# Edge ranking: the slot look-up in bf16, with each running position split into a coarse and a fine part

A Trainium2 kernel in raw Bass, reviewed for correctness before it was run.

## The reference

~~~python
import numpy as np
import jax
import jax.numpy as jnp
def _softmax(x, axis=-1):
    return jax.nn.softmax(x, axis=axis)
def _gelu(x):
    return jax.nn.gelu(x, approximate=True)
def _silu(x):
    return jax.nn.silu(x)
def _sigmoid(x):
    return jax.nn.sigmoid(x)
def _layernorm(x, axis=-1, eps=1e-05):
    m = jnp.mean(x, axis=axis, keepdims=True)
    v = jnp.var(x, axis=axis, keepdims=True)
    return (x - m) / jnp.sqrt(v + eps)
def _scatter_add(tgt, idx, src, axis=0):
    return tgt.at[idx].add(src)
def _segment_sum(src, seg, n):
    return jax.ops.segment_sum(src, seg, n)
kernel_name = 'mk_gnn_preln_d4_gnn_r32_aa65f3'
def setup_inputs(seed: int=0):
    np.random.seed(seed)
    _w = jnp.asarray
    def _rec_inputs():
        import jax
        import jax.numpy as jnp
        _gk = jax.random.key(seed)
        x = -0.0006008 + 1.001 * jax.random.normal(jax.random.fold_in(_gk, 1), (3125, 256), jnp.float32)
        src = jax.random.randint(jax.random.fold_in(_gk, 2), (50000,), 0, 3125, jnp.int32)
        dst = jnp.minimum((3125 * jax.random.uniform(jax.random.fold_in(_gk, 3), (50000,)) ** 2.0).astype(jnp.int32), 99999)
        _o = jnp.argsort(dst, stable=True)
        src = src[_o]
        dst = dst[_o]
        edge_type_8 = jax.random.randint(jax.random.fold_in(_gk, 13), (50000,), 0, 8, jnp.int32)
        return (x, src, dst, edge_type_8)
    x, src, dst, edge_type_8 = _rec_inputs()
    def _L0_gnn_setup():
        import jax, jax.numpy as jnp
        import numpy as np
        LN_EPS = 1e-05
        def layer_norm(h, gamma, beta):
            mu = jnp.mean(h, axis=-1, keepdims=True)
            var = jnp.mean(jnp.square(h - mu), axis=-1, keepdims=True)
            return (h - mu) * jax.lax.rsqrt(var + LN_EPS) * gamma + beta
        def gcn_conv(x, src, dst, W, b, n_nodes):
            h = x @ W
            deg = jax.ops.segment_sum(jnp.ones_like(src, dtype=h.dtype), dst, num_segments=n_nodes)
            dinv = jax.lax.rsqrt(jnp.maximum(deg, 1.0))
            norm = dinv[src] * dinv[dst]
            msg = h[src] * norm[:, None]
            return jax.ops.segment_sum(msg, dst, num_segments=n_nodes) + b
        key = jax.random.key(seed)
        ks = jax.random.split(key, 8)
        N, E, Cin, Ch, Cout = (10000, 5000, 256, 512, 256)
        x = jax.random.normal(ks[0], (N, Cin), dtype=jnp.float32)
        edge_index = jax.random.randint(ks[1], (2, E), 0, N, dtype=jnp.int64)
        W1 = jax.random.normal(ks[2], (Cin, Ch), dtype=jnp.float32) * (1.0 / np.sqrt(Cin))
        b1 = jnp.zeros((Ch,), dtype=jnp.float32)
        gamma1 = jnp.ones((Ch,), dtype=jnp.float32)
        beta1 = jnp.zeros((Ch,), dtype=jnp.float32)
        W2 = jax.random.normal(ks[3], (Ch, Cout), dtype=jnp.float32) * (1.0 / np.sqrt(Ch))
        b2 = jnp.zeros((Cout,), dtype=jnp.float32)
        gamma2 = jnp.ones((Cout,), dtype=jnp.float32)
        beta2 = jnp.zeros((Cout,), dtype=jnp.float32)
        return {'x': x, 'edge_index': edge_index, 'W1': W1, 'b1': b1, 'gamma1': gamma1, 'beta1': beta1, 'W2': W2, 'b2': b2, 'gamma2': gamma2, 'beta2': beta2}
    _L0_gnn_all = _L0_gnn_setup()
    _L0_gnn_in = {k: v for k, v in _L0_gnn_all.items() if k in ('W1', 'b1', 'gamma1', 'beta1', 'W2', 'b2', 'gamma2', 'beta2')}
    del _L0_gnn_all
    def _L1_gnn_setup():
        import jax, jax.numpy as jnp
        import numpy as np
        key = jax.random.key(seed)
        k1, k2, k3 = jax.random.split(key, 3)
        N, E, D_IN, D_OUT = (3125, 100000, 256, 256)
        x = jax.random.normal(k1, (N, D_IN), dtype=jnp.float32)
        W = jax.random.normal(k2, (D_OUT, D_IN), dtype=jnp.float32) * (1.0 / np.sqrt(D_IN))
        edge_index = jax.random.randint(k3, (2, E), 0, N, dtype=jnp.int32)
        return {'x': x, 'W': W, 'edge_index': edge_index}
    _L1_gnn_all = _L1_gnn_setup()
    _L1_gnn_in = {k: v for k, v in _L1_gnn_all.items() if k in ('W',)}
    del _L1_gnn_all
    def _L2_gnn_setup():
        import jax, jax.numpy as jnp
        import numpy as np
        N_NODES = 50000
        N_EDGES = 12500
        G_DIM = 256
        H1 = 128
        H2 = 64
        HEADS = 4
        N_REL = 8
        BN_EPS = 1e-05
        LEAKY_SLOPE = 0.01
        def _rgcn(x, src, dst, edge_type, weight, root, bias):
            xw = jnp.einsum('nd,rdh->rnh', x, weight)
            m = xw[edge_type, src]
            N = x.shape[0]
            R = weight.shape[0]
            seg = dst * R + edge_type
            cnt = jax.ops.segment_sum(jnp.ones((m.shape[0],), m.dtype), seg, num_segments=N * R)
            m = m / jnp.maximum(cnt[seg], 1.0)[:, None]
            agg = jax.ops.segment_sum(m, dst, num_segments=N)
            return agg + x @ root + bias
        def _transformer_conv(x, src, dst, heads, wq, bq, wk, bk, wv, bv, wskip, bskip):
            N = x.shape[0]
            d = wq.shape[1] // heads
            q = (x @ wq + bq).reshape(N, heads, d)
            k = (x @ wk + bk).reshape(N, heads, d)
            v = (x @ wv + bv).reshape(N, heads, d)
            score = jnp.sum(q[dst] * k[src], axis=-1) / jnp.sqrt(jnp.asarray(d, x.dtype))
            smax = jax.ops.segment_max(score, dst, num_segments=N)
            smax = jnp.where(jnp.isfinite(smax), smax, 0.0)
            e = jnp.exp(score - jax.lax.stop_gradient(smax)[dst])
            den = jax.ops.segment_sum(e, dst, num_segments=N)
            alpha = e / jnp.maximum(den, 1e-16)[dst]
            out = jax.ops.segment_sum(alpha[:, :, None] * v[src], dst, num_segments=N)
            out = out.reshape(N, heads * d)
            return out + x @ wskip + bskip
        key = jax.random.key(seed)
        ks = jax.random.split(key, 16)
        HD = HEADS * H2
        return {'node_features': jax.random.normal(ks[0], (N_NODES, G_DIM), jnp.float32), 'edge_index': jax.random.randint(ks[1], (2, N_EDGES), 0, N_NODES, jnp.int64), 'edge_type': jax.random.randint(ks[2], (N_EDGES,), 0, N_REL, jnp.int64), 'heads': HEADS, 'rgcn_weight': jax.random.normal(ks[3], (N_REL, G_DIM, H1), jnp.float32) * 0.05, 'rgcn_root': jax.random.normal(ks[4], (G_DIM, H1), jnp.float32) * 0.05, 'rgcn_bias': jnp.zeros((H1,), jnp.float32), 'wq': jax.random.normal(ks[5], (H1, HD), jnp.float32) * 0.05, 'bq': jnp.zeros((HD,), jnp.float32), 'wk': jax.random.normal(ks[6], (H1, HD), jnp.float32) * 0.05, 'bk': jnp.zeros((HD,), jnp.float32), 'wv': jax.random.normal(ks[7], (H1, HD), jnp.float32) * 0.05, 'bv': jnp.zeros((HD,), jnp.float32), 'wskip': jax.random.normal(ks[8], (H1, HD), jnp.float32) * 0.05, 'bskip': jnp.zeros((HD,), jnp.float32), 'bn_gamma': jnp.ones((HD,), jnp.float32), 'bn_beta': jnp.zeros((HD,), jnp.float32)}
    _L2_gnn_all = _L2_gnn_setup()
    _L2_gnn_in = {k: v for k, v in _L2_gnn_all.items() if k in ('rgcn_weight', 'rgcn_root', 'rgcn_bias', 'wq', 'bq', 'wk', 'bk', 'wv', 'bv', 'wskip', 'bskip', 'bn_gamma', 'bn_beta')}
    del _L2_gnn_all
    def _L3_gnn_setup():
        import jax, jax.numpy as jnp
        import numpy as np
        N = 3125
        E = 50000
        IN_FEATS = 256
        OUT_FEATS = 256
        MAXK = 32
        def _maxk(x, k):
            _, idx = jax.lax.top_k(x, k)
            rows = jnp.arange(x.shape[0])[:, None]
            mask = jnp.zeros_like(x).at[rows, idx].set(1.0)
            return x * mask
        key = jax.random.key(seed)
        k1, k2, k3, k4, k5 = jax.random.split(key, 5)
        feat = jax.random.normal(k1, (N, IN_FEATS), dtype=jnp.float32)
        W_self = jax.random.normal(k2, (IN_FEATS, OUT_FEATS), dtype=jnp.float32) * (1.0 / np.sqrt(IN_FEATS))
        W_neigh = jax.random.normal(k3, (IN_FEATS, OUT_FEATS), dtype=jnp.float32) * (1.0 / np.sqrt(IN_FEATS))
        src = jax.random.randint(k4, (E,), 0, N, dtype=jnp.int64)
        dst = jax.random.randint(k5, (E,), 0, N, dtype=jnp.int64)
        return {'feat': feat, 'W_self': W_self, 'W_neigh': W_neigh, 'src': src, 'dst': dst}
    _L3_gnn_all = _L3_gnn_setup()
    _L3_gnn_in = {k: v for k, v in _L3_gnn_all.items() if k in ('W_self', 'W_neigh')}
    del _L3_gnn_all
    return {'x': x, 'src': src, 'dst': dst, 'edge_type_8': edge_type_8, 'L0_gnn_W1': _L0_gnn_in['W1'], 'L0_gnn_b1': _L0_gnn_in['b1'], 'L0_gnn_gamma1': _L0_gnn_in['gamma1'], 'L0_gnn_beta1': _L0_gnn_in['beta1'], 'L0_gnn_W2': _L0_gnn_in['W2'], 'L0_gnn_b2': _L0_gnn_in['b2'], 'L0_gnn_gamma2': _L0_gnn_in['gamma2'], 'L0_gnn_beta2': _L0_gnn_in['beta2'], 'L1_gnn_W': _L1_gnn_in['W'], 'L2_gnn_rgcn_weight': _L2_gnn_in['rgcn_weight'], 'L2_gnn_rgcn_root': _L2_gnn_in['rgcn_root'], 'L2_gnn_rgcn_bias': _L2_gnn_in['rgcn_bias'], 'L2_gnn_wq': _L2_gnn_in['wq'], 'L2_gnn_bq': _L2_gnn_in['bq'], 'L2_gnn_wk': _L2_gnn_in['wk'], 'L2_gnn_bk': _L2_gnn_in['bk'], 'L2_gnn_wv': _L2_gnn_in['wv'], 'L2_gnn_bv': _L2_gnn_in['bv'], 'L2_gnn_wskip': _L2_gnn_in['wskip'], 'L2_gnn_bskip': _L2_gnn_in['bskip'], 'L2_gnn_bn_gamma': _L2_gnn_in['bn_gamma'], 'L2_gnn_bn_beta': _L2_gnn_in['bn_beta'], 'L3_gnn_W_self': _L3_gnn_in['W_self'], 'L3_gnn_W_neigh': _L3_gnn_in['W_neigh']}
def reference(x, src, dst, edge_type_8, L0_gnn_W1, L0_gnn_b1, L0_gnn_gamma1, L0_gnn_beta1, L0_gnn_W2, L0_gnn_b2, L0_gnn_gamma2, L0_gnn_beta2, L1_gnn_W, L2_gnn_rgcn_weight, L2_gnn_rgcn_root, L2_gnn_rgcn_bias, L2_gnn_wq, L2_gnn_bq, L2_gnn_wk, L2_gnn_bk, L2_gnn_wv, L2_gnn_bv, L2_gnn_wskip, L2_gnn_bskip, L2_gnn_bn_gamma, L2_gnn_bn_beta, L3_gnn_W_self, L3_gnn_W_neigh):
    import jax
    import jax.numpy as jnp
    def _L0_gnn_ref(x, edge_index, W1, b1, gamma1, beta1, W2, b2, gamma2, beta2):
        import jax, jax.numpy as jnp
        import numpy as np
        LN_EPS = 1e-05
        def layer_norm(h, gamma, beta):
            mu = jnp.mean(h, axis=-1, keepdims=True)
            var = jnp.mean(jnp.square(h - mu), axis=-1, keepdims=True)
            return (h - mu) * jax.lax.rsqrt(var + LN_EPS) * gamma + beta
        def gcn_conv(x, src, dst, W, b, n_nodes):
            h = x @ W
            deg = jax.ops.segment_sum(jnp.ones_like(src, dtype=h.dtype), dst, num_segments=n_nodes)
            dinv = jax.lax.rsqrt(jnp.maximum(deg, 1.0))
            norm = dinv[src] * dinv[dst]
            msg = h[src] * norm[:, None]
            return jax.ops.segment_sum(msg, dst, num_segments=n_nodes) + b
        n = x.shape[0]
        loops = jnp.arange(n, dtype=edge_index.dtype)
        src = jnp.concatenate([edge_index[0], loops])
        dst = jnp.concatenate([edge_index[1], loops])
        h = gcn_conv(x, src, dst, W1, b1, n)
        h = jax.nn.relu(layer_norm(h, gamma1, beta1))
        g = gcn_conv(h, src, dst, W2, b2, n)
        g = jax.nn.relu(layer_norm(g, gamma2, beta2))
        return g
    def _L1_gnn_ref(x, W, edge_index):
        import jax, jax.numpy as jnp
        import numpy as np
        N = x.shape[0]
        loops = jnp.arange(N, dtype=edge_index.dtype)
        src = jnp.concatenate([edge_index[0], loops])
        dst = jnp.concatenate([edge_index[1], loops])
        deg = jax.ops.segment_sum(jnp.ones_like(src, dtype=x.dtype), src, num_segments=N)
        deg_rsqrt = jax.lax.rsqrt(deg)
        vals = deg_rsqrt[src] * deg_rsqrt[dst]
        h = x @ W.T
        msgs = vals[:, None] * h[dst]
        out = jax.ops.segment_sum(msgs, src, num_segments=N)
        return out
    def _L2_gnn_ref(node_features, edge_index, edge_type, heads, rgcn_weight, rgcn_root, rgcn_bias, wq, bq, wk, bk, wv, bv, wskip, bskip, bn_gamma, bn_beta):
        import jax, jax.numpy as jnp
        import numpy as np
        N_NODES = 50000
        N_EDGES = 12500
        G_DIM = 256
        H1 = 128
        H2 = 64
        HEADS = 4
        N_REL = 8
        BN_EPS = 1e-05
        LEAKY_SLOPE = 0.01
        def _rgcn(x, src, dst, edge_type, weight, root, bias):
            xw = jnp.einsum('nd,rdh->rnh', x, weight)
            m = xw[edge_type, src]
            N = x.shape[0]
            R = weight.shape[0]
            seg = dst * R + edge_type
            cnt = jax.ops.segment_sum(jnp.ones((m.shape[0],), m.dtype), seg, num_segments=N * R)
            m = m / jnp.maximum(cnt[seg], 1.0)[:, None]
            agg = jax.ops.segment_sum(m, dst, num_segments=N)
            return agg + x @ root + bias
        def _transformer_conv(x, src, dst, heads, wq, bq, wk, bk, wv, bv, wskip, bskip):
            N = x.shape[0]
            d = wq.shape[1] // heads
            q = (x @ wq + bq).reshape(N, heads, d)
            k = (x @ wk + bk).reshape(N, heads, d)
            v = (x @ wv + bv).reshape(N, heads, d)
            score = jnp.sum(q[dst] * k[src], axis=-1) / jnp.sqrt(jnp.asarray(d, x.dtype))
            smax = jax.ops.segment_max(score, dst, num_segments=N)
            smax = jnp.where(jnp.isfinite(smax), smax, 0.0)
            e = jnp.exp(score - jax.lax.stop_gradient(smax)[dst])
            den = jax.ops.segment_sum(e, dst, num_segments=N)
            alpha = e / jnp.maximum(den, 1e-16)[dst]
            out = jax.ops.segment_sum(alpha[:, :, None] * v[src], dst, num_segments=N)
            out = out.reshape(N, heads * d)
            return out + x @ wskip + bskip
        src, dst = (edge_index[0], edge_index[1])
        h = _rgcn(node_features, src, dst, edge_type, rgcn_weight, rgcn_root, rgcn_bias)
        out = _transformer_conv(h, src, dst, heads, wq, bq, wk, bk, wv, bv, wskip, bskip)
        mean = jnp.mean(out, axis=0)
        var = jnp.mean((out - mean) ** 2, axis=0)
        y = bn_gamma * (out - mean) * jax.lax.rsqrt(var + BN_EPS) + bn_beta
        return jnp.where(y >= 0, y, LEAKY_SLOPE * y)
    def _L3_gnn_ref(feat, W_self, W_neigh, src, dst):
        import jax, jax.numpy as jnp
        import numpy as np
        N = 3125
        E = 50000
        IN_FEATS = 256
        OUT_FEATS = 256
        MAXK = 32
        def _maxk(x, k):
            _, idx = jax.lax.top_k(x, k)
            rows = jnp.arange(x.shape[0])[:, None]
            mask = jnp.zeros_like(x).at[rows, idx].set(1.0)
            return x * mask
        n = feat.shape[0]
        h_self = feat @ W_self
        h_neigh = feat @ W_neigh
        h_sparse = _maxk(h_neigh, MAXK)
        msg = h_sparse[src]
        summed = jax.ops.segment_sum(msg, dst, num_segments=n)
        deg = jax.ops.segment_sum(jnp.ones((src.shape[0],), dtype=feat.dtype), dst, num_segments=n)
        neigh = summed / jnp.maximum(deg, 1.0)[:, None]
        return h_self + neigh
    edge_index = jnp.stack([src, dst])
    h = jnp.maximum(_layernorm(x, axis=-1), 0.0)
    x = x + _L0_gnn_ref(h, edge_index, L0_gnn_W1, L0_gnn_b1, L0_gnn_gamma1, L0_gnn_beta1, L0_gnn_W2, L0_gnn_b2, L0_gnn_gamma2, L0_gnn_beta2)
    h = jnp.maximum(_layernorm(x, axis=-1), 0.0)
    x = x + _L1_gnn_ref(h, L1_gnn_W, edge_index)
    h = jnp.maximum(_layernorm(x, axis=-1), 0.0)
    x = x + _L2_gnn_ref(h, edge_index, edge_type_8, 4, L2_gnn_rgcn_weight, L2_gnn_rgcn_root, L2_gnn_rgcn_bias, L2_gnn_wq, L2_gnn_bq, L2_gnn_wk, L2_gnn_bk, L2_gnn_wv, L2_gnn_bv, L2_gnn_wskip, L2_gnn_bskip, L2_gnn_bn_gamma, L2_gnn_bn_beta)
    h = jnp.maximum(_layernorm(x, axis=-1), 0.0)
    x = x + _L3_gnn_ref(h, L3_gnn_W_self, L3_gnn_W_neigh, src, dst)
    return x
_drawn_inputs = setup_inputs
def setup_inputs(seed=0):
    import zlib
    import numpy as np
    out = dict(_drawn_inputs(seed))
    spreads = {'L0_gnn_b1': (0.0, 0.1),
     'L0_gnn_gamma1': (1.0, 0.2),
     'L0_gnn_beta1': (0.0, 0.1),
     'L0_gnn_b2': (0.0, 0.1),
     'L0_gnn_gamma2': (1.0, 0.2),
     'L0_gnn_beta2': (0.0, 0.1),
     'L2_gnn_rgcn_bias': (0.0, 2.0),
     'L2_gnn_bq': (0.0, 0.8),
     'L2_gnn_bk': (0.0, 2.0),
     'L2_gnn_bv': (0.0, 2.0),
     'L2_gnn_bskip': (0.0, 2.0),
     'L2_gnn_bn_gamma': (1.0, 0.2),
     'L2_gnn_bn_beta': (0.0, 0.1)}
    factors = {}
    for name, (base, spread) in spreads.items():
        noise = np.random.default_rng([zlib.crc32(name.encode()), seed]).standard_normal(out[name].shape)
        drawn = base * np.exp(spread * noise) if base else spread * noise
        out[name] = jnp.asarray(drawn.astype(out[name].dtype))
    for name, factor in factors.items():
        out[name] = (out[name] * factor).astype(out[name].dtype)
    return out
~~~

## The kernel before

This version passed the check below.

Parts that the change does not touch are left out, as marked.

~~~python
from contextlib import ExitStack
import concourse.bass as bass
from concourse import mybir
P = 128
N = 3125
C = 256
E = 50000
NB = -(-N // P)
TAIL = N - (NB - 1) * P
NPAD = NB * P
EP = 125
EC = E // EP
QUAD = 4
NQ = 4
BODY = NQ * QUAD
HALF = BODY // 2
T = -(-((E + NB * (P - 1)) // P) // BODY) * BODY
TP = -(-((E + NB * NB * (P - 1)) // P) // 512) * 512
HEADS = 4
HD = C // HEADS
NREL = 8
H1 = 128
CW = 512
MAXK = 32
HCH = 20
RCH = 8
DEPTH = 4
AW = C + NREL
BIG = 2.0 ** 127
LN_EPS = 1e-5
BN_EPS = 1e-5
SLOPE = 0.01
F32 = mybir.dt.float32
BF16 = mybir.dt.bfloat16
I32 = mybir.dt.int32
U16 = mybir.dt.uint16
ALU = mybir.AluOpType
ACT = mybir.ActivationFunctionType
AX = mybir.AxisListType.X
DVE_ENGINE = mybir.EngineType.DVE
PE_ENGINE = mybir.EngineType.PE
class Chain:
    def __init__(self, eng, sem):
        self.eng, self.sem, self.n = eng, sem, 0
    def done(self, ins):
        self.n += 1
        ins.then_inc(self.sem, 1)
        self.eng.wait_ge(self.sem, self.n)
def hold(eng, sem, value, passed):
    eng.wait_ge(sem, value)
    eng.sem_inc(passed, 1)
def spread(ap, shape):
    return ap.unsqueeze(2).to_broadcast(shape)
def repeat(ap, shape):
    return ap.unsqueeze(1).to_broadcast(shape)
def block_numbers(nc, engine, table, first, n):
    _, regs = nc.values_load_multi_w_load_instructions(
        table[0:1, bass.ds(first, n)], engines=(engine,), min_val=0, max_val=NB - 1,
        skip_runtime_bounds_check_because="counts of blocks that start at or before a tile, less one")
    return regs
def onehots_of(dve, k, out, key, at, width):
    parts, groups = out.shape[0], out.shape[1]
    full = [parts, groups, width, QUAD]
    return dve.tensor_tensor(
        out, k.iota_q[0:parts, 0:width, :].unsqueeze(1).to_broadcast(full),
        key[:, bass.ds(at, groups * QUAD)].rearrange("p (g j) -> p g j", j=QUAD).unsqueeze(2).to_broadcast(full),
        ALU.is_equal)
class IndirectCount:
    def __init__(self, nc, ctx):
        self.sems = [ctx.enter_context(nc.semaphore(f"indirect{i}")) for i in range(NQ)]
        self.before = 0
    def after(self, bodies):
        return bodies * (16 * QUAD) + self.before
    def end(self, bodies):
        self.before += 16 * QUAD * bodies
class Order:
    def __init__(self, sb, dram):
        self.block = sb("dst_block", [1, T], I32)
        self.other = sb("dst_other", [P, T], I32)
        self.low = sb("dst_low", [P, T], F32)
        self.kind = sb("dst_kind", [P, T], F32)
        self.key = sb("dst_key", [P, T], F32)
        self.records = dram("dst_records", [P * T, 4], F32)
def rank_edges(nc, block, ctx, n, low_b, high_b, low_width, tiles_n, k, slot_i, tile_group, count, by_node, extra):
    def sb(name, shape, dt):
        return ctx.enter_context(nc.sbuf_tensor(f"{n}_{name}", shape, dt))
    def ps(name, shape, dt):
        return ctx.enter_context(nc.psum_tensor(f"{n}_{name}", shape, dt))
    def sem(name):
        return ctx.enter_context(nc.semaphore(f"{n}_{name}"))
    W = low_width
    is_low = sb("is_low", [EP, 2, HCH // QUAD, W, QUAD], BF16)
    is_high = sb("is_high", [EP, 2, HCH // QUAD, NB, QUAD], BF16)
    step_low, step_high = (
        t.rearrange("p s g w j -> p (s g) w j")[:, 0:DEPTH * RCH // QUAD].rearrange("p (s g) w j -> p s g w j", s=DEPTH)
        for t in (is_low[:, :, :, :, :], is_high[:, :, :, :, :]))
    seen = sb("seen", [W, NB, EC + 1], F32)
    going = sb("going", [W, NB, EC + 1], BF16)
    low_t = sb("low_t", [W, DEPTH, RCH, EP], F32)
    low_tb = sb("low_tb", [W, DEPTH, RCH, EP], BF16)
    before = sb("before", [W, DEPTH, RCH, NB], F32)
    same = sb("same", [EP, 2, RCH, EP], BF16)
    picked = sb("picked", [EP, 2, RCH, NB], F32)
    slot = sb("slot", [EP, EC], F32)
    part_i = sb("part_i", [EP, EC], I32)
    tile_i = sb("tile_i", [EP, EC], I32)
    part_f = sb("part_f", [EP, EC], F32)
    small_i = sb("small_i", [W, NB], I32)
    tiles = sb("tiles", [W, NB], F32)
    ends = sb("ends", [W, NB], F32)
    starts = sb("starts", [W, NB + 1], F32)
    groups_w = 1 if by_node else W
    starts_n = NB if by_node else NB + 1
    started = sb("started", [groups_w, starts_n, tiles_n], BF16)
    group_f = sb("group_f", [groups_w, tiles_n], F32)
    lefts = [sb(f"is_left{i}", [EP, 2, HCH // QUAD, P, QUAD], BF16) if e[0] is not low_b else is_low
             for i, e in enumerate(extra)]
    rights = [sb(f"is_right{i}", [EP, 2, HCH // QUAD, e[2], QUAD], BF16) for i, e in enumerate(extra)]
    nothing = sb("nothing", [P, 256], BF16)
    hist_ps = [ps(f"hist{s}", [P, 512], F32) for s in range(2)]
    turn_ps = [ps(f"turn{s}", [P, RCH, P], BF16) for s in range(2)]
    pair_ps = ps("pair", [EP, 2, 2, 512], F32)
    total_ps = hist_ps
    slot_ps = hist_ps
    extra_bank = [turn_ps[i][:, :, :].rearrange("p a b -> p (a b)").bitcast(F32) for i in range(len(extra))]
    (onehots, hist_done, hist_copied, passed_act, chain, totals_ready, totals_done, tiles_ready, prefix_ready,
     ranked_onehots, turned, turned_copied, paired, masked, looked_up, picked_done, ranks_done, nothing_ready,
     extra_taken, groups_ready, groups_done) = (sem(x) for x in (
         "onehots", "hist_done", "hist_copied", "passed_act", "chain", "totals_ready", "totals_done", "tiles_ready",
         "prefix_ready", "ranked_onehots", "turned", "turned_copied", "paired", "masked", "looked_up",
         "picked_done", "ranks_done", "nothing_ready", "extra_taken", "groups_ready", "groups_done"))
    def column(onehot, buffer, j):
        return onehot[:, buffer, j // QUAD, :, j % QUAD]
    steps = EC // RCH
    prologue, bodies = 1, (steps - 3) // DEPTH
    def each_step(eng, run):
        for r in range(prologue):
            run(r, r % DEPTH)
        with eng.Fori(0, bodies, 1) as it:
            for u in range(DEPTH):
                run(it * DEPTH + (prologue + u), (prologue + u) % DEPTH)
        for r in range(prologue + bodies * DEPTH, steps):
            run(r, r % DEPTH)
    def is_last(step, n):
        return isinstance(step, int) and step >= steps - n
    @block.vector
    def _(dve):
        ch = Chain(dve, chain)
        dve.sem_inc(hist_done, 2)
        dve.memset(nothing[:, :], 0.0).then_inc(nothing_ready, 1)
        with dve.Fori(0, EC // (2 * HCH), 1) as it:
            for s in range(2):
                at = it * (2 * HCH) + s * HCH
                dve.wait_ge(hist_done, it * 2 + s + 1)
                onehots_of(dve, k, is_low[:, s], low_b, at, W)
                for (left, right, width, _), l, r in zip(extra, lefts, rights):
                    if l is not is_low:
                        onehots_of(dve, k, l[:, s], left, at, P)
# ... lines 159 to 165 left out
        if by_node:
            dve.tensor_reduce(count[:, :], seen[:, :, 1:EC + 1], AX, ALU.add).then_inc(totals_ready, 1)
            dve.wait_ge(totals_done, 1)
            ch.done(dve.tensor_scalar(small_i[:, :], total_ps[1][0:W, 0:NB], float(P - 1), None, ALU.add))
        else:
            ch.done(dve.tensor_reduce(tiles[:, :], seen[:, :, 1:EC + 1], AX, ALU.add))
            ch.done(dve.tensor_scalar(small_i[:, :], tiles[:, :], float(P - 1), None, ALU.add))
        ch.done(dve.tensor_scalar(small_i[:, :], small_i[:, :], 7, None, ALU.logical_shift_right))
        if by_node:
            ch.done(dve.tensor_copy(tiles[:, :], small_i[:, :]))
            ch.done(dve.tensor_tensor_scan(ends[:, :], k.ones[0:W, 0:NB], tiles[:, :], 0.0, ALU.mult, ALU.add))
            ch.done(dve.tensor_tensor(starts[:, 0:NB], ends[:, :], tiles[:, :], ALU.subtract))
            ch.done(dve.scalar_tensor_tensor(seen[:, :, 0], starts[:, 0:NB], float(P), total_ps[0][0:W, 0:NB],
                                             ALU.mult, ALU.add))
        else:
            dve.tensor_copy(tiles[:, :], small_i[:, :]).then_inc(totals_ready, 1)
            dve.wait_ge(totals_done, 1)
            ch.done(dve.tensor_copy(tiles[:, :], total_ps[1][0:W, 0:NB]))
            ch.done(dve.tensor_tensor_scan(ends[:, :], k.ones[0:W, 0:NB], tiles[:, :], 0.0, ALU.mult, ALU.add))
            dve.tensor_copy(starts[:, NB:NB + 1], ends[:, NB - 1:NB])
            ch.done(dve.tensor_tensor(starts[:, 0:NB], ends[:, :], tiles[:, :], ALU.subtract))
            ch.done(dve.tensor_tensor(starts[:, 0:NB], starts[:, 0:NB], total_ps[0][0:W, 0:NB], ALU.add))
            ch.done(dve.tensor_scalar(seen[:, :, 0], starts[:, 0:NB], float(P), None, ALU.mult))
        flat = seen[:, :, :].rearrange("p h t -> p (h t)")
        dve.tensor_tensor_scan(flat, going[:, :, :].rearrange("p h t -> p (h t)"), flat, 0.0,
                               ALU.mult, ALU.add).then_inc(prefix_ready, 1)
        def compare(step, b):
            onehots_of(dve, k, step_low[:, b], low_b, step * RCH, W)
            onehots_of(dve, k, step_high[:, b], high_b, step * RCH, NB).then_inc(ranked_onehots, 1)
        def mask(step, b):
            dve.wait_ge(paired, step + 1)
            for q in range(2):
                last = dve.tensor_tensor(
                    same[:, b % 2, 4 * q:4 * q + 4],
                    pair_ps[:, b % 2, q, 0:4 * EP].rearrange("p (j e) -> p j e", j=4),
                    repeat(k.earlier[0:EP, 0:EP], [EP, 4, EP]), ALU.mult)
            last.then_inc(masked, 1)
        def pick(step, b):
            dve.wait_ge(looked_up, step + 1)
            dve.tensor_tensor(picked[:, b % 2].rearrange("p (g j) h -> p g j h", j=QUAD),
                              slot_ps[b % 2][0:EP, 0:RCH * NB].rearrange("p (g j h) -> p g j h", j=QUAD, h=NB),
                              step_high[:, b].rearrange("p g h j -> p g j h"), ALU.mult).then_inc(picked_done, 1)
        def total(step, b):
            dve.wait_ge(picked_done, step + 1)
            dve.tensor_reduce(slot[:, bass.ds(step * RCH, RCH)], picked[:, b % 2], AX, ALU.add).then_inc(ranks_done, 1)
        def run(step, b):
            if not is_last(step, 2):
                compare(step + 2, (b + 2) % DEPTH)
            if not (isinstance(step, int) and step == 0):
                pick(step - 1, (b - 1) % DEPTH)
            mask(step, b)
            if not (isinstance(step, int) and step == 0):
                total(step - 1, (b - 1) % DEPTH)
        compare(0, 0)
        compare(1, 1)
        each_step(dve, run)
        pick(steps - 1, (steps - 1) % DEPTH)
        total(steps - 1, (steps - 1) % DEPTH)
        dve.wait_ge(ranks_done, EC // RCH)
        ch.done(dve.tensor_copy(slot_i[:, :], slot[:, :]))
        dve.tensor_scalar(part_i[:, :], slot_i[:, :], P - 1, None, ALU.bitwise_and)
        ch.done(dve.tensor_scalar(tile_i[:, :], slot_i[:, :], 7, None, ALU.logical_shift_right))
        dve.tensor_copy(part_f[:, :], part_i[:, :])
        ch.done(dve.tensor_copy(slot[:, :], tile_i[:, :]))
        dve.scalar_tensor_tensor(slot_i[:, :], part_f[:, :], float(tiles_n), slot[:, :], ALU.mult, ALU.add)
        for h in range(starts_n):
            last = dve.tensor_scalar(started[:, h], k.iota_t[0:groups_w, 0:tiles_n], starts[0:groups_w, h:h + 1], None,
                                     ALU.is_ge)
        if by_node:
            ch.done(last)
            dve.tensor_reduce(group_f[:, :], started[:, :, :].rearrange("p h t -> p t h"), AX, ALU.add)\
               .then_inc(groups_ready, 1)
            dve.wait_ge(groups_ready, 1)
# ... lines 239 to 242 left out
        else:
            dve.wait_ge(groups_done, 1)
            for c in range(0, tiles_n, 512):
                dve.tensor_scalar(tile_group[:, c:c + 512], pair_ps[0:1, 0, c // 512, :], -1.0, float(NB * NB),
                                  ALU.add, ALU.min)
    @block.tensor
    def _(pe):
        pe.wait_ge(nothing_ready, 1)
        for bank in extra_bank:
            pe.matmul(bank[:, 0:256], nothing[:, 0:P], nothing[:, :], start=True, stop=False, skip_group_check=True)
        with pe.Fori(0, EC // (2 * HCH), 1) as it:
            for s in range(2):
                pe.wait_ge(onehots, it * 2 + s + 1)
                pe.wait_ge(hist_copied, it * 2 + s + 1)
                for j in range(HCH):
                    for (_, _, width, _), l, r, bank in zip(extra, lefts, rights, extra_bank):
                        pe.matmul(bank[:, 0:width], column(l, s, j), column(r, s, j), start=False, stop=False,
                                  skip_group_check=True)
                    last = pe.matmul(hist_ps[s][0:W, j * NB:(j + 1) * NB], column(is_low, s, j),
                                     column(is_high, s, j), start=True, stop=True)
                last.then_inc(hist_done, 1)
        pe.wait_ge(totals_ready, 1)
        of = count if by_node else tiles
        pe.matmul(total_ps[0][0:W, 0:NB], k.earlier[0:W, 0:W], of[:, :], start=True, stop=True)
        pe.matmul(total_ps[1][0:W, 0:NB], k.ones[0:W, 0:W], of[:, :], start=True, stop=True)\
          .then_inc(totals_done, 1)
        pe.wait_ge(prefix_ready, 1)
        if extra:
            pe.wait_ge(extra_taken, 1)
        def turn(step, b):
            pe.wait_ge(ranked_onehots, step + 1)
            for j in range(RCH):
                last = pe.transpose(turn_ps[b % 2][0:W, j, 0:EP], column(step_low, b, j), k.ident_b[0:EP, 0:EP])
            last.then_inc(turned, 1)
        def pair(step, b):
            pe.wait_ge(turned_copied, step + 1)
            for j in range(RCH):
                last = pe.matmul(pair_ps[:, b % 2, j // 4, j % 4 * EP:(j % 4 + 1) * EP], low_tb[:, b, j],
                                 low_tb[:, b, j], start=True, stop=True)
            last.then_inc(paired, 1)
        def look_up(step, b):
            pe.wait_ge(masked, step + 1)
            for j in range(RCH):
                out = slot_ps[b % 2][0:EP, j * NB:(j + 1) * NB]
                pe.matmul(out, low_t[:, b, j], before[:, b, j], start=True, stop=False)
                last = pe.matmul(out, same[:, b % 2, j], column(step_high, b, j), start=False, stop=True)
            last.then_inc(looked_up, 1)
        def run(step, b):
            if not (isinstance(step, int) and step == 0):
                look_up(step - 1, (b - 1) % DEPTH)
            pair(step, b)
            if not is_last(step, 2):
                turn(step + 2, (b + 2) % DEPTH)
        turn(0, 0)
        turn(1, 1)
        each_step(pe, run)
        look_up(steps - 1, (steps - 1) % DEPTH)
        if not by_node:
            pe.wait_ge(groups_ready, 1)
            for c in range(0, tiles_n, 512):
                for h in range(starts_n):
                    last = pe.matmul(pair_ps[0:1, 0, c // 512, :], k.one_b[0:W, :], started[:, h, c:c + 512],
                                     start=(h == 0), stop=(h == starts_n - 1))
            last.then_inc(groups_done, 1)
    @block.scalar
    def _(act):
        act.sem_inc(hist_copied, 2)
        act.activation(going[:, :, :].rearrange("p h t -> p (h t)"),
                       k.iota_t[0:W, 0:1].to_broadcast([W, NB * (EC + 1)]), ACT.Copy, bias=1.0, scale=0.0)\
           .then_inc(passed_act, 1)
        act.wait_ge(passed_act, 1)
        act.activation(going[:, :, 0], k.iota_t[0:W, 0:NB], ACT.Copy, scale=0.0)
        with act.Fori(0, EC // (2 * HCH), 1) as it:
            for s in range(2):
                hold(act, hist_done, it * 2 + s + 3, passed_act)
                act.copy(seen[:, :, bass.ds(it * (2 * HCH) + s * HCH + 1, HCH)],
                         hist_ps[s][0:W, 0:HCH * NB].rearrange("p (t h) -> p h t", t=HCH)).then_inc(hist_copied, 1)
        def copy(step, b):
            if isinstance(step, int):
                act.wait_ge(turned, step + 1)
            else:
                hold(act, turned, step + 1, passed_act)
            act.copy(before[:, b], seen[:, :, bass.ds(step * RCH, RCH)].rearrange("p h t -> p t h"))
            act.copy(low_tb[:, b], turn_ps[b % 2][0:W, :, 0:EP])
            act.copy(low_t[:, b], turn_ps[b % 2][0:W, :, 0:EP]).then_inc(turned_copied, 1)
        act.wait_ge(prefix_ready, 1)
        each_step(act, copy)
def scatter_records(nc, block, ctx, n, records, slot_i, record, moved):
    slots = ctx.enter_context(nc.sbuf_tensor(f"{n}_slots", [EP, NQ, QUAD], I32))
    rows = ctx.enter_context(nc.sbuf_tensor(f"{n}_rows", [EP, NQ, QUAD, record.shape[2]], record.dtype))
    staged = ctx.enter_context(nc.semaphore(f"{n}_staged"))
    written = moved.sems
    passed = ctx.enter_context(nc.semaphore(f"{n}_passed_pool"))
    bodies = EC // BODY
    @block.gpsimd
    def _(pool):
        def stage(it, i, first):
            at = it * BODY + i * QUAD
            if not first:
                hold(pool, written[i], moved.after(it), passed)
            pool.tensor_copy(slots[:, i], slot_i[:, bass.ds(at, QUAD)])
            pool.tensor_copy(rows[:, i], record[:, bass.ds(at, QUAD), :]).then_inc(staged, 1)
        def body(it, first):
            stage(it, 0, first)
            for i in range(NQ):
                if i + 1 < NQ:
                    stage(it, i + 1, first)
                hold(pool, staged, it * NQ + i + 1, passed)
                for j in range(QUAD):
                    pool.indirect_dma_start(records, bass.IndirectOffsetOnAxis(ap=slots[:, i, j:j + 1], axis=0),
                                            rows[:, i, j], None).then_inc(written[i], 16)
        body(0, True)
        with pool.Fori(1, bodies, 1) as it:
            body(it, False)
        for i in range(NQ):
            pool.wait_ge(written[i], moved.after(bodies))
    moved.end(bodies)
def fetch_records(nc, block, ctx, o):
    got = ctx.enter_context(nc.sbuf_tensor("dst_got", [P, T, 4], F32))
    fetched = ctx.enter_context(nc.semaphore("dst_fetched"))
# ... lines 363 to 372 left out
class Phase:
    def __init__(self, nc, ctx, name):
        self.nc, self.ctx, self.name = nc, ctx, name
    def sb(self, name, shape, dt=F32):
        return self.ctx.enter_context(self.nc.sbuf_tensor(f"{self.name}_{name}", shape, dt))
    def ps(self, name, shape, dt=F32):
        return self.ctx.enter_context(self.nc.psum_tensor(f"{self.name}_{name}", shape, dt))
    def sem(self, name):
        return self.ctx.enter_context(self.nc.semaphore(f"{self.name}_{name}"))
class Consts:
    pass
def make_consts(nc, ctx, sb):
    k = Consts()
    k.iota_t = sb("iota_t", [P, TP], F32)
    k.iota_q = sb("iota_q", [P, 2 * P, QUAD], BF16)
    k.ident = sb("ident", [P, P], F32)
# ... lines 389 to 391 left out
    k.earlier = sb("earlier", [P, P], F32)
    return k
class Keys:
    def __init__(self, nc, ctx):
        def sb(name, shape, dt):
            return ctx.enter_context(nc.sbuf_tensor(name, shape, dt))
# ... lines 398 to 403 left out
def setup(nc, ctx, k, e, A, records, pair_records):
    f = Phase(nc, ctx, "setup")
    iota_i = f.sb("iota_i", [P, TP], I32)
    filler = f.sb("filler", [P, T, 4])
    pair_filler = f.sb("pair_filler", [P, TP, 2], BF16)
    src_i, dst_i, kind_i, low_i, high_i = (f.sb(n, [EP, EC], I32) for n in ("src", "dst", "kind", "low", "high"))
    kind_f = f.sb("kind_f", [EP, EC])
    (loaded, pool_step, iota_ready, cleared, filler_ready, filled, step) = (f.sem(n) for n in (
        "loaded", "pool_step", "iota_ready", "cleared", "filler_ready", "filled", "step"))
    with nc.Block() as block:
# ... lines 414 to 424 left out
        def _(pool):
            pool.iota(iota_i[:, :], [[1, TP]], base=0, channel_multiplier=0).then_inc(iota_ready, 1)
            pool.memset(k.ones[:, :], 1.0)
            pool.memset(k.one_b[:, :], 1.0)
# ... lines 429 to 460 left out
def blocks(t, width=C):
    return t[:, 0:NB * width].rearrange("p (b c) -> p b c", b=NB)
def inverse_root(dve, ch, y, a, t):
    ch.done(dve.reciprocal(y, y))
# ... lines 465 to 468 left out
def degrees(nc, count_d, count_s, root_d, root_s, mean_d):
    with ExitStack() as ctx, nc.Block() as block:
# ... lines 471 to 476 left out
        def _(dve):
            ch = Chain(dve, step)
            dve.tensor_scalar(a[:, 0], count_d[:, :], 1.0, None, ALU.add)
            dve.tensor_scalar(a[:, 1], count_s[:, :], 1.0, None, ALU.add).then_inc(added, 1)
            ch.done(dve.tensor_scalar(mean_d[:, :], count_d[:, :], 1.0, None, ALU.max))
            ch.done(dve.reciprocal(mean_d[:, :], mean_d[:, :]))
            dve.wait_ge(rooted, 1)
# ... lines 484 to 490 left out
def norm_relu(nc, name, src, dst, width, scale=None, gamma=None, beta=None, add_to=None):
    with ExitStack() as ctx, nc.Block() as block:
# ... lines 493 to 503 left out
        def _(dve):
            ch = Chain(dve, step)
            ch.done(dve.tensor_reduce(mean[:, :], s3, AX, ALU.add))
            ch.done(dve.tensor_scalar(mean[:, :], mean[:, :], 1.0 / width, None, ALU.mult))
            dve.tensor_tensor(d3, s3, spread(mean[:, :], full), ALU.subtract).then_inc(centred, 1)
            dve.wait_ge(squared, 1)
            ch.done(dve.tensor_reduce(a[:, :], q3, AX, ALU.add))
            dve.tensor_scalar(a[:, :], a[:, :], 1.0 / width, LN_EPS, ALU.mult, ALU.add).then_inc(var_ready, 1)
            dve.wait_ge(rooted, 1)
            inverse_root(dve, ch, y[:, :], a[:, :], t[:, :])
            if gamma is None:
                if scale is not None:
                    ch.done(dve.tensor_tensor(y[:, :], y[:, :], scale[:, :], ALU.mult))
                ch.done(dve.scalar_tensor_tensor(d3, d3, 0.0, spread(y[:, :], full), ALU.max, ALU.mult))
                return
            ch.done(dve.tensor_tensor(d3, d3, spread(y[:, :], full), ALU.mult))
            ch.done(dve.tensor_tensor(d3, d3, repeat(gamma[:, :], full), ALU.mult))
            ch.done(dve.tensor_tensor(d3, d3, repeat(beta[:, :], full), ALU.add))
            if add_to is not None:
                ch.done(dve.scalar_tensor_tensor(blocks(add_to, width), d3, 0.0, blocks(add_to, width),
                                                 ALU.max, ALU.add))
            else:
                ch.done(dve.scalar_tensor_tensor(d3, d3, 0.0, spread(scale[:, :], full), ALU.max, ALU.mult))
        @block.scalar
        def _(act):
# ... lines 529 to 532 left out
DB = 5
def dense(nc, name, k, src, kc, nout, weight_loads, outs):
    with ExitStack() as ctx, nc.Block() as block:
# ... lines 536 to 549 left out
        def _(act):
            with act.Fori(0, NB // DB, 1) as it:
                act.copy(staged_rows[:, :, :].rearrange("p j c -> p (j c)"),
                         src[:, bass.ds(it * (DB * kc * P), DB * kc * P)]).then_inc(staged, 1)
                for j in range(DB):
                    act.wait_ge(turned, it * DB + j + 1)
                    act.copy(rows_t[:, j], turn[j % 2][:, :, :]).then_inc(turned_copied, 1)
        @block.tensor
        def _(pe):
# ... lines 559 to 578 left out
        def _(dve):
            dve.sem_inc(copied, 2)
            with dve.Fori(0, NB // DB, 1) as it:
                for j in range(DB):
                    hold(dve, product, it * DB + j + 1, passed_dve)
                    for c0, width, dst, bias in outs:
                        for a in range(c0, c0 + width, 512):
                            n = min(512, c0 + width - a)
                            to = dst[:, bass.ds((it * DB + j) * width + (a - c0), n)]
                            if bias is None:
                                last = dve.tensor_copy(to, prod[j % 2][:, a:a + n])
# ... lines 590 to 592 left out
def whole(weight):
    return lambda w: [(w[:, :, :], weight.rearrange("(k p) n -> p k n", p=P))]
def gather_rows(f, block, index, table, rows, width, landed, used):
    slots = f.sb("slots", [P, NQ, QUAD], I32)
# ... lines 597 to 599 left out
    def _(pool):
        with pool.Fori(0, T // BODY, 1) as it:
            def stage(i):
                hold(pool, used, it * BODY + (i + 1) * QUAD, passed)
                pool.tensor_copy(slots[:, i], index[:, bass.ds(it * BODY + i * QUAD, QUAD)]).then_inc(staged, 1)
            stage(0)
            for i in range(NQ):
                hold(pool, staged, it * NQ + i + 1, passed)
                for j in range(QUAD):
                    if j == 2 and i + 1 < NQ:
                        stage(i + 1)
                    pool.indirect_dma_start(rows[:, i * QUAD + j, 0:width], None, table,
                                            bass.IndirectOffsetOnAxis(ap=slots[:, i, j:j + 1], axis=0))\
                        .then_inc(landed[i], 16)
def select_matrix(dve, k, o, sel, it, s):
    return dve.tensor_tensor(sel[:, s * HALF:(s + 1) * HALF], repeat(k.iota_t[:, 0:P], [P, HALF, P]),
                             spread(o.low[:, bass.ds(it * BODY + s * HALF, HALF)], [P, HALF, P]), ALU.is_equal)
def select_kind(dve, k, o, out, it, s):
    return dve.tensor_tensor(out, repeat(k.iota_t[:, 0:NREL], [P, HALF, NREL]),
                             spread(o.kind[:, bass.ds(it * BODY + s * HALF, HALF)], [P, HALF, NREL]), ALU.is_equal)
def add_tiles(nc, dve, o, accs, width, bank, it, first, n, done, done_start, added, lead):
    regs = block_numbers(nc, DVE_ENGINE, o.block, it * BODY + first, n)
    for i in range(n):
        tile = it * BODY + first + i
        dve.wait_ge(done, tile + done_start + 1)
        dve.wait_ge(added, tile + lead - 1)
        to = accs[i % 2][:, bass.ds(regs[i] * width, width)]
        dve.tensor_tensor(to, bank(first + i)[:, 0:width], to, ALU.add).then_inc(added, 1)
STREAM = TP // 2
# ... lines 629 to 682 left out
CH = 5
def neighbour_sums(nc, name, k, adj_dram, g, acc, turned=False):
    with ExitStack() as ctx, nc.Block() as block:
        f = Phase(nc, ctx, name)
# ... lines 687 to 741 left out
        if turned:
            @block.scalar
            def _(act):
                with act.Fori(0, NB // DB, 1) as it:
                    for j in range(DB):
                        for c in range(chunks):
                            n = (it * DB + j) * chunks + c
                            act.wait_ge(flipped, n + 1)
                            act.copy(count_t[:, c], turn[c % 2][:, 0:CH]).then_inc(flipped_copied, 1)
        @block.vector
        def _(dve):
# ... lines 753 to 762 left out
def aggregate_kinds(nc, name, k, moved, o, index, table, share, accs):
    with ExitStack() as ctx, nc.Block() as block:
# ... lines 765 to 780 left out
        def _(dve):
            dve.sem_inc(added, 4)
            def weigh(it, i):
                n = it * NQ + i + 1
                quad = slice(i * QUAD, (i + 1) * QUAD)
                dve.wait_ge(shares, n)
                dve.tensor_tensor(part[:, quad], share_ps[i % 2][:, :, :], kinds[:, quad], ALU.mult).then_inc(parted, 1)
                dve.wait_ge(parted, n)
                dve.tensor_reduce(weight[:, quad], part[:, quad], AX, ALU.add).then_inc(weighed, 1)
                dve.wait_ge(weighed, n)
                dve.wait_ge(landed[i], moved.after(it + 1))
# ... lines 792 to 805 left out
        def _(act):
            with act.Fori(0, T // BODY, 1) as it:
                for i in range(NQ):
                    act.wait_ge(turned, it * NQ + i + 1)
                    act.copy(sel_t[:, i * QUAD:(i + 1) * QUAD], turn[i % 2][:, :, :]).then_inc(turned_copied, 1)
        @block.tensor
        def _(pe):
# ... lines 813 to 844 left out
def edge_scores(nc, name, k, moved, o, table_k, q, scores):
    with ExitStack() as ctx, nc.Block() as block:
# ... lines 847 to 858 left out
        def _(dve):
            dve.sem_inc(scored, BODY)
            with dve.Fori(0, T // BODY, 1) as it:
                for s in range(2):
                    select_matrix(dve, k, o, sel, it, s).then_inc(sel_ready, 1)
                for i in range(NQ):
# ... lines 865 to 871 left out
                    dve.tensor_reduce(scores[:, bass.ds(it * BODY + i * QUAD, QUAD), :],
                                      rows[:, i * QUAD:(i + 1) * QUAD].rearrange("p j (h d) -> p j h d", h=HEADS),
                                      AX, ALU.add).then_inc(scored, QUAD)
        @block.scalar
        def _(act):
            with act.Fori(0, T // BODY, 1) as it:
                for i in range(NQ):
                    act.wait_ge(turned, it * NQ + i + 1)
                    act.copy(sel_t[:, i % 2], turn[i % 2][:, :, :]).then_inc(sel_t_ready, 1)
        @block.tensor
        def _(pe):
# ... lines 883 to 899 left out
G = T * HEADS // P
LOW = 2.0 ** 126
def softmax_weights(nc, name, k, o, scores, ends_dram, carry_dram):
    with ExitStack() as ctx, nc.Block() as block:
# ... lines 904 to 944 left out
        def _(act):
# ... lines 946 to 951 left out
            act.wait_ge(ends_turned, 1)
            act.copy(ends_t[:, :], bank[0][0:4 * G, 0]).then_inc(ends_copied, 1)
            act.wait_ge(carry_turned, 1)
            act.copy(carry_t[:, :, :].rearrange("p a g -> p (a g)"), bank[1][:, 0, 0:2 * G]).then_inc(carry_copied, 1)
            act.wait_ge(below, 1)
            act.activation(st[:, :], tmp[:, :], ACT.Exp, scale=float(HD) ** -0.5).then_inc(weights, 1)
# ... lines 958 to 962 left out
        def _(dve):
# ... lines 964 to 998 left out
            for i, pen in enumerate((pen_f, pen_b)):
                ch.done(dve.tensor_tensor(grouped(pen), grouped(pen), spread(carry_t[:, i], [P, G, P]), ALU.add))
                ch.done(dve.tensor_tensor(tmp[:, :], tmp[:, :], pen[:, :], ALU.max))
            dve.tensor_tensor(tmp[:, :], st[:, :], tmp[:, :], ALU.subtract).then_inc(below, 1)
        @block.sync
        def _(sp):
# ... lines 1005 to 1014 left out
def mix_values(nc, name, k, moved, o, table_v, weights, accs):
    with ExitStack() as ctx, nc.Block() as block:
# ... lines 1017 to 1047 left out
        def _(act):
            with act.Fori(0, T // BODY, 1) as it:
                for i in range(NQ):
                    hold(act, tile_done, it * BODY + (i + 1) * QUAD, passed_act)
                    act.copy(rows[:, i * QUAD:(i + 1) * QUAD, C:width], weights_of(it, i)).then_inc(copied, 1)
        @block.tensor
        def _(pe):
# ... lines 1055 to 1066 left out
def keep_largest(nc, name, src, dst):
    with ExitStack() as ctx, nc.Block() as block:
# ... lines 1069 to 1084 left out
        def _(dve):
            with dve.Fori(0, NB // DB, 1) as it:
                hold(dve, staged, it + 1, passed_dve)
                for r in range(rounds):
                    for j in range(DB):
                        if r > 0:
                            hold(dve, struck, it * (rounds * DB) + (r - 1) * DB + j + 1, passed_dve)
                        dve.max(eight[:, j], left[:, j]).then_inc(found, 1)
                    for j in range(DB):
                        n = it * (rounds * DB) + r * DB + j + 1
# ... lines 1095 to 1101 left out
def batch_norm(nc, name, k, y, gamma, beta, x):
    with ExitStack() as ctx, nc.Block() as block:
# ... lines 1104 to 1125 left out
        def _(dve):
            ch = Chain(dve, step)
            dve.wait_ge(summed, 1)
            ch.done(dve.tensor_scalar(mean[:, :], sum_ps[0][:, :], 1.0 / N, None, ALU.mult))
            dve.tensor_tensor(y3, y3, repeat(mean[:, :], full), ALU.subtract).then_inc(centred, 1)
            dve.wait_ge(summed, 2)
            dve.tensor_scalar(a[:, :], sum_ps[1][:, :], 1.0 / N, BN_EPS, ALU.mult, ALU.add).then_inc(var_ready, 1)
# ... lines 1133 to 1184 left out
def build(nc, A, out):
    with ExitStack() as top:
        def sb(name, shape, dt=F32):
            return top.enter_context(nc.sbuf_tensor(name, shape, dt))
        def dram(name, shape, dt=F32):
            return nc.dram_tensor(name, shape, dt, kind="Internal").ap()
# ... lines 1191 to 1206 left out
        with ExitStack() as ctx:
            pair_block = ctx.enter_context(nc.sbuf_tensor("pair_block", [1, TP], I32))
            places = ctx.enter_context(nc.sbuf_tensor("places", [P, 2, TP], BF16))
# ... lines 1210 to 1218 left out
            with ExitStack() as c:
                places_in = c.enter_context(nc.sbuf_tensor("places_in", [P, TP, 2], BF16))
# ... lines 1221 to 1223 left out
            with ExitStack() as c:
                adj = c.enter_context(nc.sbuf_tensor("adj", [P, NB * NPAD + P], U16))
# ... lines 1226 to 1389 left out
_INS = ['x', 'src', 'dst', 'edge_type_8', 'L0_gnn_W1', 'L0_gnn_b1', 'L0_gnn_gamma1', 'L0_gnn_beta1', 'L0_gnn_W2',
# ... lines 1391 to 1393 left out
def kernel(**inputs):
# ... lines 1395 to 1400 left out
    for name in _INS:
# ... lines 1402 to 1406 left out
        A[name] = nc.dram_tensor(f"in_{name}", a.shape, _mybir.dt.from_np(a.dtype), kind="ExternalInput").ap()
    out = nc.dram_tensor("out", (N, C), F32, kind="ExternalOutput").ap()
# ... lines 1409 to 1412 left out
~~~

## The change

The look-up of each edge's slot used fp32 matmuls, because a running position can reach 131072 and bf16 cannot hold it. The change splits every position into a multiple of 512 and a remainder of at most 256 in magnitude, both of which bf16 holds exactly. One bf16 matmul per column then fetches both parts side by side, and the count of earlier equal edges is added to the fine part. The vector engine masks both parts with the high one-hot and sums them back into one slot number, and the separate fp32 copy of the turned one-hots goes away.

~~~diff
--- before.py
+++ after.py
@@ -24,8 +24,10 @@
 MAXK = 32
 HCH = 20
 RCH = 8
 DEPTH = 4
+ROUND_512 = 1.5 * 2.0 ** 32
+assert P * max(T, TP) <= 256 * 512
 AW = C + NREL
 BIG = 2.0 ** 127
 LN_EPS = 1e-5
 BN_EPS = 1e-5
@@ -95,13 +97,12 @@
         t.rearrange("p s g w j -> p (s g) w j")[:, 0:DEPTH * RCH // QUAD].rearrange("p (s g) w j -> p s g w j", s=DEPTH)
         for t in (is_low[:, :, :, :, :], is_high[:, :, :, :, :]))
     seen = sb("seen", [W, NB, EC + 1], F32)
     going = sb("going", [W, NB, EC + 1], BF16)
-    low_t = sb("low_t", [W, DEPTH, RCH, EP], F32)
-    low_tb = sb("low_tb", [W, DEPTH, RCH, EP], BF16)
-    before = sb("before", [W, DEPTH, RCH, NB], F32)
+    low_t = sb("low_t", [W, DEPTH, RCH, EP], BF16)
+    before = sb("before", [W, DEPTH, RCH, 2, NB], BF16)
     same = sb("same", [EP, 2, RCH, EP], BF16)
-    picked = sb("picked", [EP, 2, RCH, NB], F32)
+    picked = sb("picked", [EP, 2, RCH, 2, NB], F32)
     slot = sb("slot", [EP, EC], F32)
     part_i = sb("part_i", [EP, EC], I32)
     tile_i = sb("tile_i", [EP, EC], I32)
     part_f = sb("part_f", [EP, EC], F32)
@@ -130,8 +131,10 @@
          "prefix_ready", "ranked_onehots", "turned", "turned_copied", "paired", "masked", "looked_up",
          "picked_done", "ranks_done", "nothing_ready", "extra_taken", "groups_ready", "groups_done"))
     def column(onehot, buffer, j):
         return onehot[:, buffer, j // QUAD, :, j % QUAD]
+    def slots_by_high(b):
+        return slot_ps[b % 2][0:EP, 0:RCH * 2 * NB].rearrange("p (j a h) -> p j a h", a=2, h=NB)
     steps = EC // RCH
     prologue, bodies = 1, (steps - 3) // DEPTH
     def each_step(eng, run):
         for r in range(prologue):
@@ -186,10 +189,12 @@
             ch.done(dve.tensor_tensor(starts[:, 0:NB], ends[:, :], tiles[:, :], ALU.subtract))
             ch.done(dve.tensor_tensor(starts[:, 0:NB], starts[:, 0:NB], total_ps[0][0:W, 0:NB], ALU.add))
             ch.done(dve.tensor_scalar(seen[:, :, 0], starts[:, 0:NB], float(P), None, ALU.mult))
         flat = seen[:, :, :].rearrange("p h t -> p (h t)")
-        dve.tensor_tensor_scan(flat, going[:, :, :].rearrange("p h t -> p (h t)"), flat, 0.0,
-                               ALU.mult, ALU.add).then_inc(prefix_ready, 1)
+        coarse = going[:, :, :].rearrange("p h t -> p (h t)")
+        ch.done(dve.tensor_tensor_scan(flat, coarse, flat, 0.0, ALU.mult, ALU.add))
+        ch.done(dve.tensor_scalar(coarse, flat, ROUND_512, ROUND_512, ALU.add, ALU.subtract))
+        dve.tensor_tensor(flat, flat, coarse, ALU.subtract).then_inc(prefix_ready, 1)
         def compare(step, b):
             onehots_of(dve, k, step_low[:, b], low_b, step * RCH, W)
             onehots_of(dve, k, step_high[:, b], high_b, step * RCH, NB).then_inc(ranked_onehots, 1)
         def mask(step, b):
@@ -201,14 +206,18 @@
                     repeat(k.earlier[0:EP, 0:EP], [EP, 4, EP]), ALU.mult)
             last.then_inc(masked, 1)
         def pick(step, b):
             dve.wait_ge(looked_up, step + 1)
-            dve.tensor_tensor(picked[:, b % 2].rearrange("p (g j) h -> p g j h", j=QUAD),
-                              slot_ps[b % 2][0:EP, 0:RCH * NB].rearrange("p (g j h) -> p g j h", j=QUAD, h=NB),
-                              step_high[:, b].rearrange("p g h j -> p g j h"), ALU.mult).then_inc(picked_done, 1)
+            for g in range(RCH // QUAD):
+                last = dve.tensor_tensor(
+                    picked[:, b % 2, g * QUAD:(g + 1) * QUAD],
+                    slots_by_high(b)[:, g * QUAD:(g + 1) * QUAD],
+                    step_high[:, b, g].rearrange("p h j -> p j h").unsqueeze(2).to_broadcast([EP, QUAD, 2, NB]), ALU.mult)
+            last.then_inc(picked_done, 1)
         def total(step, b):
             dve.wait_ge(picked_done, step + 1)
-            dve.tensor_reduce(slot[:, bass.ds(step * RCH, RCH)], picked[:, b % 2], AX, ALU.add).then_inc(ranks_done, 1)
+            dve.tensor_reduce(slot[:, bass.ds(step * RCH, RCH)], picked[:, b % 2].rearrange("p j a h -> p j (a h)"),
+                              AX, ALU.add).then_inc(ranks_done, 1)
         def run(step, b):
             if not is_last(step, 2):
                 compare(step + 2, (b + 2) % DEPTH)
             if not (isinstance(step, int) and step == 0):
@@ -276,17 +285,17 @@
             last.then_inc(turned, 1)
         def pair(step, b):
             pe.wait_ge(turned_copied, step + 1)
             for j in range(RCH):
-                last = pe.matmul(pair_ps[:, b % 2, j // 4, j % 4 * EP:(j % 4 + 1) * EP], low_tb[:, b, j],
-                                 low_tb[:, b, j], start=True, stop=True)
+                last = pe.matmul(pair_ps[:, b % 2, j // 4, j % 4 * EP:(j % 4 + 1) * EP], low_t[:, b, j],
+                                 low_t[:, b, j], start=True, stop=True)
             last.then_inc(paired, 1)
         def look_up(step, b):
             pe.wait_ge(masked, step + 1)
             for j in range(RCH):
-                out = slot_ps[b % 2][0:EP, j * NB:(j + 1) * NB]
-                pe.matmul(out, low_t[:, b, j], before[:, b, j], start=True, stop=False)
-                last = pe.matmul(out, same[:, b % 2, j], column(step_high, b, j), start=False, stop=True)
+                pe.matmul(slots_by_high(b)[:, j], low_t[:, b, j], before[:, b, j], start=True, stop=False)
+                last = pe.matmul(slots_by_high(b)[:, j, 0], same[:, b % 2, j], column(step_high, b, j),
+                                 start=False, stop=True)
             last.then_inc(looked_up, 1)
         def run(step, b):
             if not (isinstance(step, int) and step == 0):
                 look_up(step - 1, (b - 1) % DEPTH)
@@ -321,10 +330,10 @@
             if isinstance(step, int):
                 act.wait_ge(turned, step + 1)
             else:
                 hold(act, turned, step + 1, passed_act)
-            act.copy(before[:, b], seen[:, :, bass.ds(step * RCH, RCH)].rearrange("p h t -> p t h"))
-            act.copy(low_tb[:, b], turn_ps[b % 2][0:W, :, 0:EP])
+            for part, t in enumerate((seen, going)):
+                act.copy(before[:, b, :, part], t[:, :, bass.ds(step * RCH, RCH)].rearrange("p h t -> p t h"))
             act.copy(low_t[:, b], turn_ps[b % 2][0:W, :, 0:EP]).then_inc(turned_copied, 1)
         act.wait_ge(prefix_ready, 1)
         each_step(act, copy)
 def scatter_records(nc, block, ctx, n, records, slot_i, record, moved):
~~~

## The check

The check is the build for the chip, then a run in the instruction-level simulator with its race detector on. The run must end, and the outputs must be finite and agree with the reference within bounds. The ways it can end:

A. it passes
B. a data race: two accesses to the same memory (SBUF, PSUM or DRAM) that nothing orders, a PSUM bank conflict among them
C. a semaphore race: a wait that different increments can meet, or an increment or clear that is not ordered with a wait and can change what the wait sees
D. deadlock or hang: instructions wait on each other for ever, whether the build finds the cycle, the simulator stops, or the run times out
E. NaN or inf turns up in an output or on the way
F. wrong values: finite, but they differ from the reference by more than the check allows
G. a read of memory that was never written or still holds another tile's data, or an access out of bounds
H. the build refuses the kernel: no space, an operand or instruction that the hardware rules do not allow, or a check of the builder such as low-precision accumulation
I. the chip stops the program with an error

## The review, before the run

**Numerics of the split.** `T` is 416 and `TP` is 1024, so positions are at most 131072 and `assert P * max(T, TP) <= 256 * 512` holds with equality. `ROUND_512` lies in [2^32, 2^33), where fp32 spacing is 512, so add then subtract yields the nearest multiple of 512. That is a factor of at most 256, exact in bf16. The remainder is an integer in [-256, 256], also exact. If the intermediate were kept wider than fp32, the bf16 write would itself round to within 256, and the later subtraction would still leave an exact remainder. One-hot products and fp32 sums below 2^24 are exact, so slots equal the old ones.

**`going` reused for the coarse part.** The scan reads it, `ch.done` waits, `tensor_scalar` overwrites it, `ch.done` waits again, and the subtraction carries `prefix_ready`. ACT runs `act.wait_ge(prefix_ready, 1)` before its first copy. Each call has its own `going`, and nothing later needs the 0/1 mask. ACT's initial writes were already ordered before the scan.

**`before` and `low_t`.** ACT writes both parts of `before`, then `low_t` with `turned_copied`, one increment per step as before. PE waits for it in `pair(step)`, ahead of `look_up(step)`. Buffer reuse is at distance 4: `look_up(step-4)` runs in PE's `run(step-3)`, ahead of `turn(step)` in `run(step-2)`, whose `turned` gates the new copy. Both parts are fully written, so there are no unwritten reads.

**`slot_ps`.** The used width is 8·2·25 = 400 fp32 of a 512-column bank. `look_up(step)` waits on `masked`, and `mask(step)` follows `pick(step-1)` on DVE, so the bank read by `pick(step-2)` is free.

**`picked`.** There are two instructions with one increment on the last, the same form as `mask`. `total` waits on `picked_done`. `total(step-2)` precedes `mask(step)` in DVE order, and `pick(step)` waits for `looked_up`, which `look_up(step)` raises after its wait for `masked`. Counts of `looked_up`, `picked_done` and `ranks_done` stay at one per step, with 50 steps.

**Shapes.** `slots_by_high(b)[:, j]` is [125, 2, 25] against `before[:, b, j]` as [W, 2, 25], both operands bf16. In `pick`, each operand has three free dims (4, 2, 25); the one-hot has strides 1, 0, 4. `onehots_of` already uses three free dims, and the loop over `g` avoids a fourth. Only one input is in PSUM. The reduction is [125, 8, 50] to [125, 8]. ACT's strided bf16 outputs start on 2-byte multiples.

**Space.** `low_t` plus `low_tb` falls from 24000 to 8000 bytes per partition, `before` stays at 3200, and `picked` grows from 1600 to 3200. SBUF use falls and the bank count is unchanged.

**Least trusted: the accumulation group.** The first matmul has `start=True, stop=False` over 50 columns. The second has `stop=True` over only the first 25, so the coarse columns see a start and no stop of their own.

By the Trainium skill's "PSUM — Partial Sum Buffer", start clears written-bits over the whole bank in the touched quadrants, and `last_mm` has no observable effect. The second matmul therefore adds to the fine columns and leaves the coarse ones intact. The next `j` clears bits but not data, after both matmuls of the earlier `j` are done.

What remains is a tool check: `skip_group_check=True` elsewhere shows that group bookkeeping exists. Kept per bank and quadrant, the second matmul closes the group, since it covers the same partitions and bank. Kept per column, the next start or the DVE read could be refused. The code shown does not settle which, but the hardware's own unit is the zero region.

Chances: A 79%, B 3%, C 1%, D 1%, E 1%, F 4%, G 3%, H 7%, I 1%.

Forecast: A.

## The result

The version passed the check.

## Which parts matter

Each of these was run through the same check:

- the change without its part at lines 205 to 210 (from `dve.tensor_tensor(picked[:, b % 2].rearrange("p (g j) h -> p g j h", j`) of the kernel before: was refused by the build ("ValueError: Input dims and shape must have the same length. input_dims = [["p"], ["g", "j"], ["h"]], input_shape = [125, 8, 2, 25] /   line 226, in _: each_step(dve, run) /   line 144, in each_step: run(it * DEPTH + (prologue + u), (prologue + u) % DEPTH)")

## Why

**The split is exact.** `T` is 416 and `TP` is 1024. A running position is therefore at most 131072, and `assert P * max(T, TP) <= 256 * 512` holds with equality.

`ROUND_512` lies where fp32 numbers are 512 apart, so adding and subtracting it leaves a multiple of 512 with a factor of at most 256. The bf16 tile `going` holds that exactly. `dve.tensor_tensor(flat, flat, coarse, ALU.subtract)` leaves an integer of magnitude at most 256, which bf16 `before` also holds exactly.

Even rounding straight to bf16 would miss by at most 256 in this range, so the split has a second support. A constant with spacing 1024 would leave remainders up to 512, and odd ones above 256 would be rounded into wrong slots (not run).

**Three dependent vector instructions.** The scan, the rounding and the subtraction each read what the one before wrote. The first two go through `ch.done`, and the last carries `prefix_ready`. ACT runs `act.wait_ge(prefix_ready, 1)` before it copies `seen` and `going`.

Leaving `prefix_ready` on the scan would take away ACT's direct wait for the subtraction. Each ACT copy also waits for `turned`, which follows `ranked_onehots` from a `compare` issued after the subtraction on the vector engine, so the order would then rest on that longer chain (not run).

**The accumulation pair.** For each `j`, the first matmul starts a group over 50 columns. The second adds the count to the 25 fine columns. By the Trainium skill's "PSUM — Partial Sum Buffer", a start clears written-bits over the whole bank in the touched quadrants but leaves the data, and the stop flag has no observable effect.

The order in `look_up` matters: both matmuls of one `j` come before the start of the next. If all eight starts came first, the later ones would clear the earlier bits. On a chip, seven of the eight second matmuls would then overwrite the fine part (not run).

In `look_up` the coarse columns get no stop of their own, and neither build nor simulator objected. The pass does not show how group bookkeeping is kept.

**Reuse of buffers.**
- `before` and `low_t` have `DEPTH` = 4 copies. PE runs `look_up(step-4)` and `pair(step-4)` before `turn(step)`, whose `turned` gates the ACT copy that overwrites them.
- `slot_ps` alternates between two banks and uses 8·2·25 = 400 of 512 fp32 columns. `look_up(step)` waits for `masked`, and `mask(step)` comes after `pick(step-1)` in vector order.
- `picked` alternates too: `total(step-2)` precedes `mask(step)` in vector order, and `pick(step)` waits for `looked_up`, which `look_up(step)` raises after its wait for `masked`.
- `looked_up`, `picked_done` and `ranks_done` still rise once per step, over 50 steps.

**The pick.** Each operand has three free dimensions of 4, 2 and 25, one instruction per `g`. The run that kept the old `pick` and the old reduction in `total` was refused by the build, because the rearrange in `pick` names three dimensions and `picked[:, b % 2]` now has shape `[125, 8, 2, 25]`. That shows only that the tile's shape and this access must change together. It says nothing about the numbers or the ordering.

The evidence is one pass and one build refusal. No run isolates the rounding constant, the two `ch.done` waits or the matmul order.

## On a chip

No chip run is shown. The accumulation rests on written-bit behaviour that the PSUM skill page reports as measured on trn2, and the rounding on the VectorE page's statement that its arithmetic is fp32 internally. How often each path is met under real timing is not shown.

## The review in hindsight

The forecast was right. The deciding step was the bound on both parts: positions of at most 131072 give a factor of at most 256 and a remainder of at most 256, so bf16 loses nothing. The review also covered an intermediate wider than fp32 and showed the remainder stays exact there.

The place it trusted least, a start over 50 columns with a stop over 25, did no harm. The review separated the hardware rule, which it closed from the skill page, from the tool's own check, which the code shown could not close, and put 7% on a refusal. The pass shows there is no refusal, but not which of its two bookkeeping guesses holds. No real flaw stands out.

## What to carry to other kernels

When an fp32 matmul operand is split into bf16 parts, work out the largest value and check that each part fits the bf16 significand at that bound, equality included. When several accumulation groups share a PSUM bank and quadrants, check that every accumulating matmul of a group already started is issued before the next start in that bank that touches its quadrants, since a start clears the bank's written-bits in the touched quadrants. When a tile gains a dimension, change every rearrange of it in the same edit; the build refused the version that did not.
